# A change to a kernel

A Trainium2 kernel in raw Bass. Each change is traced through the code before it is run; then its result is given, and at the end why.

## The inputs

The reference program's inputs, by name, type and shape:

~~~text
L0_attn_x: float32 [8, 512, 128]
L0_attn_Wkqv: float32 [4, 128, 384]
L0_attn_Wm1: float32 [4, 128, 256]
L0_attn_bm1: float32 [4, 256]
L0_attn_Wm2: float32 [4, 128, 128]
L0_attn_bm2: float32 [4, 128]
L0_attn_gn_g: float32 [4, 128]
L0_attn_gn_b: float32 [4, 128]
L0_attn_Wf1: float32 [4, 128, 256]
L0_attn_bf1: float32 [4, 256]
L0_attn_Wf2: float32 [4, 256, 128]
L0_attn_bf2: float32 [4, 128]
L0_attn_ln_g: float32 [4, 128]
L0_attn_ln_b: float32 [4, 128]
L0_ffn_Wg: float32 [8, 128]
L0_ffn_We: float32 [8, 128, 128]
L0_ffn_be: float32 [8, 128]
~~~

## The kernel

This version passes the check below. Parts that the changes do not touch are left out, as marked.

~~~python
from contextlib import ExitStack
import concourse.bass as bass
from concourse import mybir
F32 = mybir.dt.float32
F32R = mybir.dt.float32r
ALU = mybir.AluOpType
ACT = mybir.ActivationFunctionType
AX = mybir.AxisListType
P = 128
EPS = 1e-5
AUG = P + 2
B1A, B1G, HALF_B1G, B2, GN_G, GN_B, BF1A, BF1B, BF2, LN_G, LN_B = range(11)
MIX, FEED, FINISH = slice(B1A, GN_G), slice(GN_G, LN_G), slice(LN_G, LN_B + 1)
def retention_moe(nc, x, Wkqv, Wm1, bm1, Wm2, bm2, gn_g, gn_b, Wf1, bf1, Wf2, bf2, ln_g, ln_b,
                  Wg, We, be, constants, out):
    NB, S, D = x.shape
    L = Wkqv.shape[0]
    E = Wg.shape[0]
    C = S // P
    ITEMS = NB * L
    CHUNKS = NB * C
    CE = C * E
    HALF = E // 2
    BATCH = NB // 2
    RC = BATCH * C
    assert D == P and C == 4 and ITEMS == CHUNKS and RC * E == P
    ctx = ExitStack()
    with ctx:
        def sb(name, *shape, dtype=F32):
            return ctx.enter_context(nc.sbuf_tensor(name, list(shape), dtype))
        def bank(name):
            return ctx.enter_context(nc.psum_tensor(name, [P, 512], F32))
        def sem(name):
            return ctx.enter_context(nc.semaphore(name))
# ... lines 35 to 55 left out
        expert_w = sb("expert_w", P, 2, E * D, dtype=F32R)
# ... lines 57 to 107 left out
        logits = sb("logits", P, CHUNKS, E)
# ... lines 109 to 114 left out
        both = sb("both", P, CHUNKS, E)
# ... lines 116 to 120 left out
        chunk_t = sb("chunk_t", P, 2, 2, P, dtype=F32R)
# ... lines 122 to 126 left out
        X1, X2, Y1, Y2, Z1, Z2 = (bank(b) for b in ("X1", "X2", "Y1", "Y2", "Z1", "Z2"))
        O = ctx.enter_context(nc.psum_tensor("O", [P, 2, 512], F32))
        X3, M1 = O[:, 0, :], O[:, 1, :]
        o_sums = O[:, :, 0:2 * AUG].rearrange("p b (c a) -> p b c a", c=2)
        def several(kind, names):
            return [kind(name) for name in names.split()]
        consts_in, kqv_in, wm1_in, wm2_in, wf_in, rows_in, gate_in, experts_in, be_in, bc_in, ones_set = several(
            sem, "consts_in kqv_in wm1_in wm2_in wf_in rows_in gate_in experts_in be_in bc_in ones_set")
        turned, turned_set, folded, folded_set, params_t, params_set, gate_t, gate_set, expert_t, expert_rounded, expert_set = several(
            sem, "turned turned_set folded folded_set params_t params_set gate_t gate_set expert_t expert_rounded expert_set")
        x_loaded = [sem(f"x_loaded{k}") for k in range(NB)]
        in_stats, in_aggr, in_var, in_rstd, xnt_set, bias_done, bias_set, stored = several(
            sem, "in_stats in_aggr in_var in_rstd xnt_set bias_done bias_set stored")
        logits_done, logits_set, route_turned, route_t_set, less_top, expo_set, route_set = several(
            sem, "logits_done logits_set route_turned route_t_set less_top expo_set route_set")
        best_set, ties_set, favour_set, choice_set, chosen_set, second_set, both_set, share_set, total_set, inverse_set = several(
            sem, "best_set ties_set favour_set choice_set chosen_set second_set both_set share_set total_set inverse_set")
        chunk_set, experts_a, experts_b, prod_a, prod_b, four_set, two_set, one_set, x_added = several(
            sem, "chunk_set experts_a experts_b prod_a prod_b four_set two_set one_set x_added")
        g_done, gram_done, scores_done, o_done = several(sem, "g_done gram_done scores_done o_done")
        gt_set, past_one, past_two, past_set, scores_set = several(sem, "gt_set past_one past_two past_set scores_set")
# ... lines 148 to 152 left out
        gn_done, y_set, f1a_done, f1b_done, gelu_a, gelu_b, f2_done, z_set = several(
            sem, "gn_done y_set f1a_done f1b_done gelu_a gelu_b f2_done z_set")
# ... lines 155 to 159 left out
        z_tok_set, ln_off_set, weights_set, b_rounded, b_set, f1_rounded, f1_set, ot_parts, y_rounded, y_rest, chunk_rounded = several(
            sem, "z_tok_set ln_off_set weights_set b_rounded b_set f1_rounded f1_set ot_parts y_rounded y_rest chunk_rounded")
        class Item:
            def __init__(self, n, layer, count):
                self.n, self.k, self.layer, self.layers, self.count = n, n % NB, layer, layer + 1, count
            last = property(lambda self: self.count(self.n))
            now = property(lambda self: self.count(self.n + 1))
            next = property(lambda self: self.count(self.n + 1 + NB))
        def slots(eng, numbers, slot, turn=None):
            counts = {}
            def count(items):
                if items not in counts:
                    counts[items] = items if turn is None else eng.snap(NB * turn + items)
                return counts[items]
            def at(j):
                if turn is None and not 0 <= j < ITEMS:
                    return None
                return Item(j, j // NB if turn is None else turn + j // NB, count)
            for n in numbers:
                slot(n, at)
        def full_slots(eng, slot):
            with eng.Fori(0, L - 1) as turn:
                slots(eng, range(3, 3 + NB), slot, turn)
            slots(eng, range(ITEMS - NB + 3, ITEMS + 3), slot)
        def last_layer(item):
            return isinstance(item.layer, int) and item.layer == L - 1
        turn_bank, fold_bank, in_bank = (X1, X2, Y1, Y2), (X3, M1, Z2, Z2), (Y1, Y2) + (X1, X2) * 3
        block = ctx.enter_context(nc.Block())
        @block.sync
        def _(sp):
            by_chunk = "(c p) d -> p c d"
            def load_x(k):
                sp.dma_start(x_in[:, k], x[k].rearrange(by_chunk, p=P)).then_inc(x_loaded[k], 16)
            sp.dma_start(const[:, :], constants).then_inc(consts_in, 16)
            load_x(0)
            sp.dma_start(kqv_raw[:, :, :], Wkqv.rearrange("l p n -> p l n")).then_inc(kqv_in, 16)
            load_x(1)
            sp.dma_start(wm1_raw[:, :, :], Wm1.rearrange("l p n -> p l n")).then_inc(wm1_in, 16)
            sp.dma_start(gate_rows[:, :], Wg).then_inc(gate_in, 16)
            first = 0
            for source, halves in ((bm1, 2), (bm2, 1), (gn_g, 1), (gn_b, 1), (bf1, 2), (bf2, 1), (ln_g, 1), (ln_b, 1)):
                for h in range(halves):
                    sp.dma_start(rows[first:first + L, :], source[:, h * D:(h + 1) * D]).then_inc(rows_in, 16)
                    first += L
            load_x(2)
            sp.dma_start(wm2_raw[:, :, :], Wm2.rearrange("l p n -> p l n")).then_inc(wm2_in, 16)
            for k in range(3, NB):
                load_x(k)
            sp.dma_start(wf1_raw[:, :, :], Wf1.rearrange("l p n -> p l n")).then_inc(wf_in, 16)
            sp.dma_start(wf2_raw[:, :, :, :], Wf2.rearrange("l (h p) n -> p l h n", h=2)).then_inc(wf_in, 16)
            sp.dma_start(expert_rows[:, :, :], We.rearrange("e o d -> o e d")).then_inc(experts_in, 16)
            sp.wait_ge(ones_set, 1)
            for j in range(P // E):
                sp.dma_start(expert_b[E * j:E * j + E, j % C], be).then_inc(be_in, 16)
            sp.dma_start(ln_bc[:, 0], ln_g.partition_broadcast(P)).then_inc(bc_in, 16)
            sp.dma_start(ln_bc[:, 1], ln_b.partition_broadcast(P)).then_inc(bc_in, 16)
            for k in range(NB):
                sp.wait_ge(result_set, k + 1)
                sp.dma_start(out[k].rearrange(by_chunk, p=P), x_in[:, k]).then_inc(stored, 16)
            sp.wait_ge(stored, 16 * NB)
        @block.tensor
        def _(pe):
            def product(dst, weights, moving):
                pe.matmul(dst, weights(0), moving(0), start=True, stop=False)
                pe.matmul(dst, weights(1), moving(0), start=False, stop=False)
                return pe.matmul(dst, weights(0), moving(1), start=False, stop=True)
            def turn_kqv(l):
                for j in range(3):
                    mm = pe.transpose(turn_bank[l][:, j * D:(j + 1) * D], kqv_raw[:, l, j * D:(j + 1) * D], ident)
                mm.then_inc(turned, 1)
            def fold(l):
                pe.wait_ge(turned_set, l + 1)
                if l == 3:
                    pe.wait_ge(folded_set, l)
                bank, w = fold_bank[l], kqv_t[:, l % 2]
                pe.matmul(bank[:, 0:D], w[:, D:2 * D], w[:, 0:D], start=True, stop=True)
                pe.matmul(bank[:, D:3 * D], w[:, 2 * D:], wm1_raw[:, l, :], start=True, stop=True).then_inc(folded, 1)
            def take_in(k, free):
                pe.wait_ge(ha_set, k + 1)
                if free:
                    pe.wait_ge(*free)
                for c in range(C):
                    mm = pe.transpose(in_bank[k][:, c * P:(c + 1) * P], ha[:, k, c, 0:D], ident)
                mm.then_inc(h_turned, 1)
            def ask_gate(k):
                pe.wait_ge(xnt_set, k + 1)
                for c in range(C):
                    i = k * C + c
                    mm = pe.matmul(Z1[:, i * E:(i + 1) * E], xnt[:, i, :], gate_w[:, :], start=True, stop=True)
                if k == NB - 1:
                    mm.then_inc(logits_done, 1)
            def bias_weights():
                pe.wait_ge(gt_set, 3)
                pe.wait_ge(past_set, 3)
                pe.wait_ge(prod_a, 1)
                pe.wait_ge(prod_b, 1)
                for batch in range(2):
                    mm = pe.transpose(X1[:, batch * P:(batch + 1) * P],
                                      route[:, batch * RC:(batch + 1) * RC, :].rearrange("p c e -> p (c e)"), ident)
                mm.then_inc(route_turned, 1)
            def route_biases():
                pe.wait_ge(route_t_set, 1)
                pe.wait_ge(be_in, 16 * (P // E))
                for k in range(NB):
                    if k >= 2:
                        pe.wait_ge(bias_set, k - 1)
                    batch, j = divmod(k, BATCH)
                    of = slice(j * CE, (j + 1) * CE)
                    pe.matmul((X1, X2)[k % 2][:, :], route_t[of, batch, :],
                              expert_b[of, :, :].rearrange("p c d -> p (c d)"),
                              start=True, stop=True).then_inc(bias_done, 1)
# ... lines 271 to 276 left out
            pe.wait_ge(gate_in, 16)
            pe.transpose(Z2[:, 0:E], gate_rows[:, :], ident[0:E, 0:E]).then_inc(gate_t, 1)
            take_in(0, None)
            fold(1)
            take_in(1, None)
            pe.wait_ge(gate_set, 1)
            ask_gate(0)
            pe.wait_ge(rows_in, 16 * 10)
            pe.transpose(Z2[:, 0:10 * L], rows[:, :], ident[0:10 * L, 0:10 * L]).then_inc(params_t, 1)
            pe.wait_ge(folded_set, 2)
            def slot(n, at):
                mine, mixing, feeding, finishing = at(n), at(n - 1), at(n - 2), at(n - 3)
                if mine:
                    k = mine.k
                    if k == 0:
                        pe.wait_ge(a_loaded, mine.layers)
                    pe.wait_ge(ht_set, mine.now)
                    if finishing:
                        pe.wait_ge(prod_a, finishing.now)
                    pe.matmul(X1[:, :], a_w[:, :], ht[:, k, :], start=True, stop=True).then_inc(g_done, 1)
                if mixing:
                    pe.wait_ge(o_set, mixing.now)
# ... lines 299 to 301 left out
                if mine:
                    pe.wait_ge(ha_set, mine.now)
                    if finishing:
                        pe.wait_ge(prod_b, finishing.now)
                    for c in range(C - 1):
                        mm = pe.matmul(X2[:, c * AUG:c * AUG + D + 1], ha[:, k, c, 0:D], ha[:, k, c, 0:D + 1],
                                       start=True, stop=True)
                    mm.then_inc(gram_done, 1)
                    pe.wait_ge(gt_set, mine.now)
                    for c in range(C):
                        mm = pe.matmul(X3[:, c * P:(c + 1) * P], ht[:, k, c * P:(c + 1) * P], gt[:, c * P:(c + 1) * P],
                                       start=True, stop=True)
                    mm.then_inc(scores_done, 1)
                if mixing:
# ... lines 316 to 319 left out
                    if feeding:
                        pe.wait_ge(gn_done, feeding.now)
                    product(Y1[:, :], lambda part: b_w[:, part, 0:D], lambda part: ot[:, part, :]).then_inc(a_done, 1)
                    product(Y2[:, :], lambda part: b_w[:, part, D:], lambda part: ot[:, part, :]).then_inc(gate_done, 1)
                if feeding:
                    pe.wait_ge(chunk_set, feeding.now)
                    if not mine:
                        pe.wait_ge(prod_a, finishing.now)
                    product(X1[:, :], lambda part: chunk_t[:, feeding.k % 2, part, :],
                            lambda part: expert_w[:, part, 0:HALF * D]).then_inc(experts_a, 1)
                if feeding:
                    if mine:
                        pe.wait_ge(past_set, mine.now)
                    else:
                        pe.wait_ge(prod_b, finishing.now)
                    product(X2[:, :], lambda part: chunk_t[:, feeding.k % 2, part, :],
                            lambda part: expert_w[:, part, HALF * D:]).then_inc(experts_b, 1)
                    if feeding.k == 0:
                        pe.wait_ge(feed_loaded, feeding.layers)
                        pe.wait_ge(f1_set, feeding.layers)
# ... lines 340 to 347 left out
                    pe.wait_ge(y_rest, feeding.now)
                    pe.matmul(Z2[:, :], f1_w[:, 0, D:], rest, start=False, stop=True).then_inc(f1b_done, 1)
                    pe.matmul(Z1[:, :], f1_w[:, 0, 0:D], rest, start=False, stop=True).then_inc(f1a_done, 1)
                if mixing:
                    pe.wait_ge(mixed_set, mixing.now)
                    pe.matmul(Y1[:, :], w2_w[:, :], mixed[:, :], start=True, stop=True).then_inc(mixed_done, 1)
                if feeding:
                    pe.wait_ge(gelu_b, feeding.now)
# ... lines 356 to 366 left out
                if mine:
                    pe.wait_ge(past_set, mine.now)
                    pe.wait_ge(scores_set, mine.now)
                    for c in range(C):
                        dst = o_sums[:, c // 2, c % 2, 0:D + 1]
# ... lines 372 to 377 left out
                if mixing:
                    pe.wait_ge(gn_parts, mixing.now)
                    pe.matmul(Y2[:, 0:1], mean_of[:, :], gn_p[:, :], start=True, stop=True).then_inc(gn_var, 1)
                if feeding:
                    if finishing and not last_layer(finishing):
# ... lines 383 to 385 left out
                        mm = pe.transpose(Z1[:, c * P:(c + 1) * P], zt[:, c * P:(c + 1) * P], ident)
                    mm.then_inc(z_turned, 1)
            slots(pe, [0], slot)
            take_in(2, (gt_set, 1))
            ask_gate(1)
            turn_kqv(2)
            take_in(3, (past_set, 1))
            pe.wait_ge(params_set, 1)
            fold(2)
            ask_gate(2)
            turn_kqv(3)
            take_in(4, (xnt_set, 3))
            fold(3)
            ask_gate(3)
            ask_gate(4)
            slots(pe, [1], slot)
            take_in(5, (past_set, 2))
            take_in(6, (gt_set, 2))
            ask_gate(5)
            take_in(7, (xnt_set, 6))
            ask_gate(6)
            pe.wait_ge(experts_in, 16)
            pe.wait_ge(xnt_set, NB)
            ask_gate(7)
            for e in range(E):
                mm = pe.transpose((X1, X2)[e // HALF][:, e % HALF * D:(e % HALF + 1) * D], expert_rows[:, e, :], ident)
            mm.then_inc(expert_t, 1)
            pe.wait_ge(expert_set, 1)
            slots(pe, [2], slot)
            bias_weights()
            route_biases()
            pe.wait_ge(bias_set, NB)
            full_slots(pe, slot)
        @block.scalar
        def _(act):
            def set_kqv(l):
                act.wait_ge(turned, l + 1)
                if l >= 2:
                    act.wait_ge(folded, l - 1)
                act.copy(kqv_t[:, l % 2], turn_bank[l][:, 0:3 * D]).then_inc(turned_set, 1)
            def set_folded(l):
                act.wait_ge(folded, l + 1)
                act.mul(a_all[:, l, :], fold_bank[l][:, 0:D], float(D) ** -0.5)
                act.copy(b_all[:, l, :], fold_bank[l][:, D:3 * D]).then_inc(folded_set, 1)
            def set_xnt(k):
                act.wait_ge(h_turned, k + 1)
                act.copy(ht[:, k, :], in_bank[k][:, :]).then_inc(ht_set, 1)
                act.copy(xnt[:, k * C:(k + 1) * C, :].rearrange("p c t -> p (c t)"), in_bank[k][:, :]).then_inc(xnt_set, 1)
            def stage_chunk(chunk, used=None):
                if used:
                    act.wait_ge(experts_b, used.now)
                    act.wait_ge(prod_b, used.now)
                act.copy(chunk_t[:, chunk.k % 2, 0, :], xnt[:, chunk.last, :]).then_inc(chunk_rounded, 1)
                act.copy(chunk_r[:, chunk.k % 2, :], route[:, chunk.last, :]).then_inc(weights_set, 1)
            def load_a(item):
                act.wait_ge(g_done, item.last)
                act.copy(a_w[:, :], a_all[:, item.layer, :]).then_inc(a_loaded, 1)
            def load_mix(item):
                act.wait_ge(*((gn_parts, item.last) if item.n else (wm2_in, 16)))
                act.copy(b_w[:, 0, :], b_all[:, item.layer, :]).then_inc(b_rounded, 1)
                act.mul(w2_w[:, :], wm2_raw[:, item.layer, :], 0.5)
                act.copy(mix_p[:, :], params[:, MIX, item.layer]).then_inc(mix_loaded, 1)
            def load_feed(item):
                act.wait_ge(*((z_set, item.last) if item.n else (wf_in, 32)))
                act.copy(f1_w[:, 0, :], wf1_raw[:, item.layer, :]).then_inc(f1_rounded, 1)
                act.copy(f2_w[:, :, :], wf2_raw[:, item.layer, :, :])
                act.copy(feed_p[:, :], params[:, FEED, item.layer]).then_inc(feed_loaded, 1)
            def slot(n, at):
# ... lines 454 to 477 left out
                if mixing:
                    if mixing.k == 0:
                        act.wait_ge(mix_loaded, mixing.layers)
                    act.wait_ge(a_done, mixing.now)
                    act.activation(a_in[:, :], Y1[:, :], ACT.Identity, bias=mix_p[:, 0:1]).then_inc(a_set, 1)
                    act.wait_ge(gate_done, mixing.now)
                    act.activation(tanh_g[:, :], Y2[:, :], ACT.Tanh, bias=mix_p[:, 2:3], scale=0.5).then_inc(tanh_set, 1)
                if feeding:
                    act.wait_ge(f1b_done, feeding.now)
                    act.activation(gelu[:, 1, :], Z2[:, :], ACT.Gelu, bias=feed_p[:, 3:4]).then_inc(gelu_b, 1)
                    act.wait_ge(f1a_done, feeding.now)
                    act.activation(gelu[:, 0, :], Z1[:, :], ACT.Gelu, bias=feed_p[:, 2:3]).then_inc(gelu_a, 1)
                if finishing:
                    act.wait_ge(ln_off_set, finishing.now)
# ... lines 492 to 494 left out
                        last = act.activation(norm[:, c, :], z_tok[:, c, :], ACT.Identity, bias=ln_off[:, c:c + 1],
                                              scale=ln_rstd[:, c:c + 1])
                    last.then_inc(norm_set, 1)
                if mixing and n > 1:
                    stage_chunk(mixing, finishing)
                if finishing and not last_layer(finishing):
                    k = finishing.k
# ... lines 502 to 521 left out
            act.wait_ge(gate_t, 1)
            act.copy(gate_w[:, :], Z2[:, 0:E]).then_inc(gate_set, 1)
            set_xnt(0)
            act.wait_ge(folded_set, 1)
            act.copy(a_w[:, :], a_all[:, 0, :]).then_inc(a_loaded, 1)
            set_folded(1)
# ... lines 528 to 531 left out
            act.mul(params[:, HALF_B1G, :], by_layer[:, B1G, :], 0.5)
            act.copy(params[:, B2:, :], by_layer[:, 2:, :]).then_inc(params_set, 1)
            act.wait_ge(params_set, 1)
            slots(act, [0], slot)
            set_xnt(2)
            set_kqv(2)
            set_xnt(3)
            set_folded(2)
            set_kqv(3)
            set_xnt(4)
            set_folded(3)
            act.wait_ge(folded_set, L)
            slots(act, [1], slot)
            for k in range(5, NB):
                set_xnt(k)
            act.wait_ge(expert_t, 1)
            for h, half in enumerate((X1, X2)):
                last = act.copy(expert_w[:, 0, h * HALF * D:(h + 1) * HALF * D], half[:, :])
            last.then_inc(expert_rounded, 1)
            act.wait_ge(less_top, 1)
            act.activation(expo[:, :, :], expo[:, :, :], ACT.Exp).then_inc(expo_set, 1)
            act.wait_ge(xnt_set, 1)
            act.wait_ge(route_set, 1)
            stage_chunk(Item(0, 0, int))
            slots(act, [2], slot)
            act.wait_ge(route_turned, 1)
            act.copy(route_t[:, :, :].rearrange("p b t -> p (b t)"), X1[:, 0:2 * P]).then_inc(route_t_set, 1)
            act.wait_ge(xnt_set, NB)
            full_slots(act, slot)
        @block.vector
        def _(dve):
# ... lines 563 to 566 left out
            def read_in(k):
                dve.wait_ge(x_loaded[k], 16)
                for c in range(C):
                    last = dve.bn_stats(in_st[:, k, c, :], x_in[:, k, c, :])
                last.then_inc(in_stats, 1)
                dve.wait_ge(in_stats, k + 1)
                for c in range(C):
                    last = dve.bn_aggr(in_mv[:, k, c, :], in_st[:, k, c, :])
                last.then_inc(in_aggr, 1)
                dve.wait_ge(in_aggr, k + 1)
                dve.tensor_scalar(in_v[:, k, :], in_mv[:, k, :, 1], EPS, None, ALU.add).then_inc(in_var, 1)
            def normalise_in(k):
                dve.wait_ge(in_rstd, k + 1)
                for c in range(C):
                    last = dve.tensor_scalar(ha[:, k, c, 0:D], x_in[:, k, c, :], in_mv[:, k, c, 0:1],
                                             in_r[:, k, c:c + 1], ALU.subtract, ALU.mult)
                last.then_inc(ha_set, 1)
            def route_all():
                one = (P, CHUNKS, E)
                preferences = preference.unsqueeze(1).to_broadcast(one)
                def wide(t):
                    return t.unsqueeze(2).to_broadcast(one)
                def choose(i, values):
                    dve.tensor_reduce(best[:, i, :], values[:, :, :], AX.X, ALU.max).then_inc(best_set, 1)
                    dve.wait_ge(best_set, i + 1)
                    dve.tensor_tensor(ties[:, i], values[:, :, :], wide(best[:, i, :]), ALU.is_ge).then_inc(ties_set, 1)
                    if i == 0:
                        dve.tensor_tensor(expo[:, :, :], values[:, :, :], wide(best[:, i, :]),
                                          ALU.subtract).then_inc(less_top, 1)
                    dve.wait_ge(ties_set, i + 1)
                    dve.tensor_tensor(favour[:, i], ties[:, i], preferences, ALU.mult).then_inc(favour_set, 1)
                    dve.wait_ge(favour_set, i + 1)
                    dve.tensor_reduce(choice[:, i, :], favour[:, i], AX.X, ALU.max).then_inc(choice_set, 1)
                    dve.wait_ge(choice_set, i + 1)
                    dve.tensor_tensor(chosen[:, i], preferences, wide(choice[:, i, :]), ALU.is_equal).then_inc(chosen_set, 1)
                    dve.wait_ge(chosen_set, i + 1)
                dve.wait_ge(logits_done, 1)
                dve.tensor_copy(logits[:, :, :].rearrange("p c e -> p (c e)"), Z1[:, 0:CHUNKS * E]).then_inc(logits_set, 1)
                dve.wait_ge(logits_set, 1)
                choose(0, logits)
                dve.scalar_tensor_tensor(second[:, :, :], chosen[:, 0], -3.0e38, logits[:, :, :],
                                         ALU.mult, ALU.add).then_inc(second_set, 1)
                dve.wait_ge(second_set, 1)
                choose(1, second)
                dve.tensor_tensor(both[:, :, :], chosen[:, 0], chosen[:, 1], ALU.add).then_inc(both_set, 1)
                dve.wait_ge(both_set, 1)
                dve.wait_ge(expo_set, 1)
                dve.tensor_tensor(share[:, :, :], both[:, :, :], expo[:, :, :], ALU.mult).then_inc(share_set, 1)
                dve.wait_ge(share_set, 1)
                dve.tensor_reduce(total[:, 0, :], share[:, :, :], AX.X, ALU.add).then_inc(total_set, 1)
                dve.wait_ge(total_set, 1)
                dve.reciprocal(total[:, 1, :], total[:, 0, :]).then_inc(inverse_set, 1)
                dve.wait_ge(inverse_set, 1)
                dve.tensor_tensor(route[:, :, :], share[:, :, :], wide(total[:, 1, :]), ALU.mult).then_inc(route_set, 1)
            def add_biases():
                for k in range(NB):
                    dve.wait_ge(bias_done, k + 1)
                    flat = x_in[:, k].rearrange("p c d -> p (c d)")
                    dve.tensor_tensor(flat, (X1, X2)[k % 2][:, :], flat, ALU.add).then_inc(bias_set, 1)
            def chunk_rest(chunk):
                dve.wait_ge(chunk_rounded, chunk.now)
                parts = chunk_t[:, chunk.k % 2]
                dve.tensor_tensor(parts[:, 1, :], xnt[:, chunk.last, :], parts[:, 0, :].bitcast(F32),
                                  ALU.subtract).then_inc(chunk_set, 1)
            def weigh(which, bank, done, chunk):
                dve.wait_ge(done, chunk.now)
                experts = slice(which * HALF, (which + 1) * HALF)
                weights = chunk_r[:, chunk.k % 2, experts].unsqueeze(2).to_broadcast((P, HALF, D))
                dve.tensor_tensor(prod[:, experts, :], bank.rearrange("p (e d) -> p e d", e=HALF), weights,
                                  ALU.mult).then_inc((prod_a, prod_b)[which], 1)
            def slot(n, at):
                mine, mixing, feeding, finishing = at(n), at(n - 1), at(n - 2), at(n - 3)
# ... lines 639 to 677 left out
                if mine:
# ... lines 679 to 681 left out
                    dve.tensor_tensor(past[:, 1, 0:D + 1], past[:, 0, 0:D + 1], X2[:, AUG:AUG + D + 1],
                                      ALU.add).then_inc(past_two, 1)
                    dve.wait_ge(past_two, mine.now)
                    dve.tensor_tensor(past[:, 2, 0:D + 1], past[:, 1, 0:D + 1], X2[:, 2 * AUG:2 * AUG + D + 1],
                                      ALU.add).then_inc(past_set, 1)
                if finishing:
                    dve.wait_ge(ones_set, 1)
# ... lines 689 to 696 left out
                if mine:
                    dve.wait_ge(scores_done, mine.now)
                    dve.tensor_tensor(scores[:, :].rearrange("p (c i) -> p c i", c=C),
                                      X3.rearrange("p (c i) -> p c i", c=C),
                                      causal.unsqueeze(1).to_broadcast((P, C, P)), ALU.mult).then_inc(scores_set, 1)
                if mixing:
                    if mixing.k == 0:
                        dve.wait_ge(mix_loaded, mixing.layers)
                    dve.wait_ge(a_set, mixing.now)
# ... lines 706 to 719 left out
                if mixing:
                    dve.wait_ge(mixed_done, mixing.now)
                    dve.bn_stats(gn_st[:, :], Y1[:, :]).then_inc(gn_stats, 1)
                if feeding:
                    if finishing:
                        dve.wait_ge(four_set, finishing.now)
                    dve.wait_ge(weights_set, feeding.now)
                    weigh(0, X1, experts_a, feeding)
                if mixing:
                    dve.wait_ge(ones_set, 1)
                    dve.wait_ge(gn_stats, mixing.now)
                    dve.bn_aggr(gn_mv[:, :], gn_st[:, :]).then_inc(gn_aggr, 1)
                    dve.wait_ge(gn_aggr, mixing.now)
                    dve.tensor_tensor(gn_m[:, :], gn_mv[:, 0:1], mix_p[:, 3:4], ALU.add).then_inc(gn_means, 1)
                if feeding:
                    weigh(1, X2, experts_b, feeding)
                if finishing:
                    x_chunk = x_in[:, :, :, :].rearrange("p k c d -> p (k c) d")[:, finishing.last, :]
# ... lines 738 to 743 left out
                if mixing:
                    dve.wait_ge(gn_mean, mixing.now)
                    dve.wait_ge(gn_means, mixing.now)
                    dve.tensor_scalar(gn_d[:, :], Y2[:, 0:1], -1.0, gn_m[:, 0:1], ALU.mult, ALU.add).then_inc(gn_dev, 1)
                    dve.tensor_scalar(gn_b2[:, :], Y2[:, 0:1], -1.0, mix_p[:, 3:4], ALU.mult, ALU.add)
                    dve.wait_ge(gn_dev, mixing.now)
                    dve.scalar_tensor_tensor(gn_p[:, :], gn_d[:, :], gn_d[:, 0:1], gn_mv[:, 1:2],
                                             ALU.mult, ALU.add).then_inc(gn_parts, 1)
                    if n > 1:
                        chunk_rest(mixing)
                if finishing and last_layer(finishing):
                    k = finishing.k
                    dve.wait_ge(ha_set, finishing.next)
                    dve.wait_ge(x_added, finishing.now)
                    dve.tensor_tensor(x_in[:, k], ha[:, k, :, 0:D], x_in[:, k], ALU.add).then_inc(result_set, 1)
            def take_in(sequences):
                for k in sequences:
                    read_in(k)
                    if k > sequences[0]:
                        normalise_in(k - 1)
                normalise_in(sequences[-1])
            take_in(range(2))
            slots(dve, [0], slot)
            take_in(range(2, 5))
            slots(dve, [1], slot)
            take_in(range(5, NB))
            dve.wait_ge(expert_rounded, 1)
            for h, half in enumerate((X1, X2)):
                cols = slice(h * HALF * D, (h + 1) * HALF * D)
                last = dve.tensor_tensor(expert_w[:, 1, cols], half[:, :], expert_w[:, 0, cols].bitcast(F32), ALU.subtract)
            last.then_inc(expert_set, 1)
            route_all()
            chunk_rest(Item(0, 0, int))
            slots(dve, [2], slot)
            add_biases()
            dve.wait_ge(bias_set, NB)
            full_slots(dve, slot)
        @block.gpsimd
        def _(pool):
            def slot(n, at):
                feeding, finishing = at(n - 2), at(n - 3)
                if feeding:
                    pool.wait_ge(gn_veps, feeding.now)
                    pool.tensor_tensor(gn_r[:, :], gn_v[:, :], minus_half[:, 0:1], ALU.pow).then_inc(gn_rstd, 1)
                if finishing:
                    pool.wait_ge(prod_a, finishing.now)
                    pool.wait_ge(prod_b, finishing.now)
                    pool.tensor_tensor(sum_four[:, :, :], prod[:, 0:4, :], prod[:, 4:8, :], ALU.add).then_inc(four_set, 1)
                    pool.wait_ge(four_set, finishing.now)
                    pool.tensor_tensor(sum_two[:, :, :], sum_four[:, 0:2, :], sum_four[:, 2:4, :], ALU.add).then_inc(two_set, 1)
                if finishing:
                    pool.wait_ge(two_set, finishing.now)
                    if finishing.n:
                        pool.wait_ge(x_added, finishing.last)
                    pool.tensor_tensor(sum_one[:, :], sum_two[:, 0, :], sum_two[:, 1, :], ALU.add).then_inc(one_set, 1)
                if feeding:
                    pool.wait_ge(y_rounded, feeding.now)
                    pool.tensor_tensor(y_parts[:, 1, :], y[:, feeding.k % 2, :], y_parts[:, 0, :].bitcast(F32),
                                       ALU.subtract).then_inc(y_rest, 1)
                if finishing:
                    k = finishing.k
                    pool.wait_ge(ln_veps, finishing.now)
                    pool.tensor_tensor(ln_rstd[:, :], ln_var[:, :], minus_half[:, :], ALU.pow).then_inc(ln_rs, 1)
                    if k == 0:
                        pool.wait_ge(finish_loaded, finishing.layers)
                    pool.wait_ge(norm_set, finishing.now)
                    weights = [ln_w[:, j, :].unsqueeze(1).to_broadcast((P, C, D)) for j in range(2)]
                    pool.tensor_tensor(scaled[:, :, :], norm[:, :, :], weights[0], ALU.mult).then_inc(scaled_set, 1)
                    pool.wait_ge(scaled_set, finishing.now)
                    pool.tensor_tensor(ha[:, k, :, 0:D], scaled[:, :, :], weights[1], ALU.add).then_inc(ha_set, 1)
            pool.wait_ge(ones_set, 1)
            for k in range(NB):
                pool.wait_ge(in_var, k + 1)
                pool.tensor_tensor(in_r[:, k, :], in_v[:, k, :], minus_half[:, :], ALU.pow).then_inc(in_rstd, 1)
            slots(pool, range(3), slot)
            full_slots(pool, slot)
_INS = ['x', 'Wkqv', 'Wm1', 'bm1', 'Wm2', 'bm2', 'gn_g', 'gn_b', 'Wf1', 'bf1', 'Wf2', 'bf2', 'ln_g', 'ln_b']
_NAMES = [f"L0_attn_{name}" for name in _INS] + ['L0_ffn_Wg', 'L0_ffn_We', 'L0_ffn_be']
def _constants(tokens, experts):
    import numpy as np
    rank = np.arange(P)
    norm = 1 + np.sqrt(np.arange(tokens, dtype=np.float32))
    preference = np.tile(experts - np.arange(experts), (P, 1))
    return np.concatenate([np.eye(P), rank[:, None] <= rank[None, :], norm.reshape(-1, P).T,
                           preference], 1).astype(np.float32)
def kernel(**inputs):
# ... lines 830 to 836 left out
    for name in _NAMES:
        a = _np.ascontiguousarray(inputs[name])
        arrays[f"in_{name}_dram"] = a
        args.append(nc.dram_tensor(f"in_{name}_dram", a.shape, _mybir.dt.from_np(a.dtype), kind="ExternalInput").ap())
    consts = _constants(x.shape[1], gate.shape[0])
    arrays["constants_dram"] = consts
    args.append(nc.dram_tensor("constants_dram", consts.shape, F32, kind="ExternalInput").ap())
    args.append(nc.dram_tensor("out_0_dram", x.shape, F32, kind="ExternalOutput").ap())
# ... lines 845 to 848 left out
~~~

## The check

Each version is built for the chip and then run in the instruction-level simulator with its race detector on. The run must end, and the outputs must be finite and agree with the reference within bounds. A version can fail by a data race, a semaphore race, a deadlock, NaN or inf, wrong values, a read of memory that it has not written, or a refusal by the build. The simulator fills memory that was never written with NaN and refuses most reads of bytes that still belong to an earlier tile.

## Change 1, to the kernel above

~~~diff
--- before.py
+++ after.py
@@ -183,7 +183,7 @@
             slots(eng, range(ITEMS - NB + 3, ITEMS + 3), slot)
         def last_layer(item):
             return isinstance(item.layer, int) and item.layer == L - 1
-        turn_bank, fold_bank, in_bank = (X1, X2, Y1, Y2), (X3, M1, Z2, Z2), (Y1, Y2) + (X1, X2) * 3
+        turn_bank, fold_bank, in_bank = (X1, X2, Z2, Z2), (X3, M1, Z2, Z2), (Y1, Y2) * 2 + (X1, X2) * 2
         block = ctx.enter_context(nc.Block())
         @block.sync
         def _(sp):
@@ -196,14 +196,15 @@
             load_x(1)
             sp.dma_start(wm1_raw[:, :, :], Wm1.rearrange("l p n -> p l n")).then_inc(wm1_in, 16)
             sp.dma_start(gate_rows[:, :], Wg).then_inc(gate_in, 16)
+            load_x(2)
+            load_x(3)
             first = 0
             for source, halves in ((bm1, 2), (bm2, 1), (gn_g, 1), (gn_b, 1), (bf1, 2), (bf2, 1), (ln_g, 1), (ln_b, 1)):
                 for h in range(halves):
                     sp.dma_start(rows[first:first + L, :], source[:, h * D:(h + 1) * D]).then_inc(rows_in, 16)
                     first += L
-            load_x(2)
             sp.dma_start(wm2_raw[:, :, :], Wm2.rearrange("l p n -> p l n")).then_inc(wm2_in, 16)
-            for k in range(3, NB):
+            for k in range(4, NB):
                 load_x(k)
             sp.dma_start(wf1_raw[:, :, :], Wf1.rearrange("l p n -> p l n")).then_inc(wf_in, 16)
             sp.dma_start(wf2_raw[:, :, :, :], Wf2.rearrange("l (h p) n -> p l h n", h=2)).then_inc(wf_in, 16)
@@ -224,13 +225,13 @@
                 pe.matmul(dst, weights(1), moving(0), start=False, stop=False)
                 return pe.matmul(dst, weights(0), moving(1), start=False, stop=True)
             def turn_kqv(l):
+                if l == 3:
+                    pe.wait_ge(folded_set, l)
                 for j in range(3):
                     mm = pe.transpose(turn_bank[l][:, j * D:(j + 1) * D], kqv_raw[:, l, j * D:(j + 1) * D], ident)
                 mm.then_inc(turned, 1)
             def fold(l):
                 pe.wait_ge(turned_set, l + 1)
-                if l == 3:
-                    pe.wait_ge(folded_set, l)
                 bank, w = fold_bank[l], kqv_t[:, l % 2]
                 pe.matmul(bank[:, 0:D], w[:, D:2 * D], w[:, 0:D], start=True, stop=True)
                 pe.matmul(bank[:, D:3 * D], w[:, 2 * D:], wm1_raw[:, l, :], start=True, stop=True).then_inc(folded, 1)
@@ -248,11 +249,13 @@
                     mm = pe.matmul(Z1[:, i * E:(i + 1) * E], xnt[:, i, :], gate_w[:, :], start=True, stop=True)
                 if k == NB - 1:
                     mm.then_inc(logits_done, 1)
+            def ask_experts(chunk):
+                pe.wait_ge(chunk_set, chunk.now)
+                for h, (bank, done) in enumerate(((X1, experts_a), (X2, experts_b))):
+                    product(bank[:, :], lambda part: chunk_t[:, chunk.k % 2, part, :],
+                            lambda part: expert_w[:, part, h * HALF * D:(h + 1) * HALF * D]).then_inc(done, 1)
             def bias_weights():
-                pe.wait_ge(gt_set, 3)
-                pe.wait_ge(past_set, 3)
-                pe.wait_ge(prod_a, 1)
-                pe.wait_ge(prod_b, 1)
+                pe.wait_ge(route_set, 1)
                 for batch in range(2):
                     mm = pe.transpose(X1[:, batch * P:(batch + 1) * P],
                                       route[:, batch * RC:(batch + 1) * RC, :].rearrange("p c e -> p (c e)"), ident)
@@ -283,7 +286,14 @@
             ask_gate(0)
             pe.wait_ge(rows_in, 16 * 10)
             pe.transpose(Z2[:, 0:10 * L], rows[:, :], ident[0:10 * L, 0:10 * L]).then_inc(params_t, 1)
+            take_in(2, (xnt_set, 1))
+            take_in(3, (xnt_set, 2))
             pe.wait_ge(folded_set, 2)
+            pe.wait_ge(params_set, 1)
+            def ask_gates(sequences):
+                for k in sequences:
+                    ask_gate(k)
+            meanwhile = {1: lambda: ask_gates(range(2, 5)), 2: lambda: ask_gates(range(5, NB))}
             def slot(n, at):
                 mine, mixing, feeding, finishing = at(n), at(n - 1), at(n - 2), at(n - 3)
                 if mine:
@@ -321,19 +331,16 @@
                         pe.wait_ge(gn_done, feeding.now)
                     product(Y1[:, :], lambda part: b_w[:, part, 0:D], lambda part: ot[:, part, :]).then_inc(a_done, 1)
                     product(Y2[:, :], lambda part: b_w[:, part, D:], lambda part: ot[:, part, :]).then_inc(gate_done, 1)
-                if feeding:
-                    pe.wait_ge(chunk_set, feeding.now)
-                    if not mine:
-                        pe.wait_ge(prod_a, finishing.now)
-                    product(X1[:, :], lambda part: chunk_t[:, feeding.k % 2, part, :],
-                            lambda part: expert_w[:, part, 0:HALF * D]).then_inc(experts_a, 1)
-                if feeding:
+                if n in meanwhile:
+                    meanwhile[n]()
+                if feeding and n > 2:
                     if mine:
                         pe.wait_ge(past_set, mine.now)
                     else:
+                        pe.wait_ge(prod_a, finishing.now)
                         pe.wait_ge(prod_b, finishing.now)
-                    product(X2[:, :], lambda part: chunk_t[:, feeding.k % 2, part, :],
-                            lambda part: expert_w[:, part, HALF * D:]).then_inc(experts_b, 1)
+                    ask_experts(feeding)
+                if feeding:
                     if feeding.k == 0:
                         pe.wait_ge(feed_loaded, feeding.layers)
                         pe.wait_ge(f1_set, feeding.layers)
@@ -386,35 +393,31 @@
                         mm = pe.transpose(Z1[:, c * P:(c + 1) * P], zt[:, c * P:(c + 1) * P], ident)
                     mm.then_inc(z_turned, 1)
             slots(pe, [0], slot)
-            take_in(2, (gt_set, 1))
+            take_in(4, (gt_set, 1))
             ask_gate(1)
-            turn_kqv(2)
-            take_in(3, (past_set, 1))
-            pe.wait_ge(params_set, 1)
-            fold(2)
-            ask_gate(2)
-            turn_kqv(3)
-            take_in(4, (xnt_set, 3))
-            fold(3)
-            ask_gate(3)
-            ask_gate(4)
+            pe.wait_ge(xnt_set, 5)
             slots(pe, [1], slot)
             take_in(5, (past_set, 2))
+            turn_kqv(2)
             take_in(6, (gt_set, 2))
-            ask_gate(5)
+            fold(2)
             take_in(7, (xnt_set, 6))
-            ask_gate(6)
+            turn_kqv(3)
+            fold(3)
+            pe.wait_ge(xnt_set, NB)
+            pe.wait_ge(folded_set, L)
+            slots(pe, [2], slot)
             pe.wait_ge(experts_in, 16)
-            pe.wait_ge(xnt_set, NB)
-            ask_gate(7)
+            pe.wait_ge(gt_set, 3)
+            pe.wait_ge(past_set, 3)
             for e in range(E):
                 mm = pe.transpose((X1, X2)[e // HALF][:, e % HALF * D:(e % HALF + 1) * D], expert_rows[:, e, :], ident)
             mm.then_inc(expert_t, 1)
             pe.wait_ge(expert_set, 1)
-            slots(pe, [2], slot)
             bias_weights()
             route_biases()
             pe.wait_ge(bias_set, NB)
+            ask_experts(Item(0, 0, int))
             full_slots(pe, slot)
         @block.scalar
         def _(act):
@@ -495,7 +498,7 @@
                         last = act.activation(norm[:, c, :], z_tok[:, c, :], ACT.Identity, bias=ln_off[:, c:c + 1],
                                               scale=ln_rstd[:, c:c + 1])
                     last.then_inc(norm_set, 1)
-                if mixing and n > 1:
+                if mixing and n > 2:
                     stage_chunk(mixing, finishing)
                 if finishing and not last_layer(finishing):
                     k = finishing.k
@@ -532,18 +535,20 @@
             act.mul(params[:, HALF_B1G, :], by_layer[:, B1G, :], 0.5)
             act.copy(params[:, B2:, :], by_layer[:, 2:, :]).then_inc(params_set, 1)
             act.wait_ge(params_set, 1)
+            set_xnt(2)
+            set_xnt(3)
             slots(act, [0], slot)
-            set_xnt(2)
+            set_xnt(4)
+            slots(act, [1], slot)
+            set_xnt(5)
             set_kqv(2)
-            set_xnt(3)
+            set_xnt(6)
             set_folded(2)
+            set_xnt(7)
             set_kqv(3)
-            set_xnt(4)
             set_folded(3)
             act.wait_ge(folded_set, L)
-            slots(act, [1], slot)
-            for k in range(5, NB):
-                set_xnt(k)
+            slots(act, [2], slot)
             act.wait_ge(expert_t, 1)
             for h, half in enumerate((X1, X2)):
                 last = act.copy(expert_w[:, 0, h * HALF * D:(h + 1) * HALF * D], half[:, :])
@@ -553,7 +558,7 @@
             act.wait_ge(xnt_set, 1)
             act.wait_ge(route_set, 1)
             stage_chunk(Item(0, 0, int))
-            slots(act, [2], slot)
+            stage_chunk(Item(1, 0, int))
             act.wait_ge(route_turned, 1)
             act.copy(route_t[:, :, :].rearrange("p b t -> p (b t)"), X1[:, 0:2 * P]).then_inc(route_t_set, 1)
             act.wait_ge(xnt_set, NB)
@@ -699,6 +704,8 @@
                     dve.tensor_tensor(scores[:, :].rearrange("p (c i) -> p c i", c=C),
                                       X3.rearrange("p (c i) -> p c i", c=C),
                                       causal.unsqueeze(1).to_broadcast((P, C, P)), ALU.mult).then_inc(scores_set, 1)
+                if n in meanwhile:
+                    meanwhile[n]()
                 if mixing:
                     if mixing.k == 0:
                         dve.wait_ge(mix_loaded, mixing.layers)
@@ -720,9 +727,8 @@
                 if mixing:
                     dve.wait_ge(mixed_done, mixing.now)
                     dve.bn_stats(gn_st[:, :], Y1[:, :]).then_inc(gn_stats, 1)
-                if feeding:
-                    if finishing:
-                        dve.wait_ge(four_set, finishing.now)
+                if feeding and n > 2:
+                    dve.wait_ge(four_set, finishing.now)
                     dve.wait_ge(weights_set, feeding.now)
                     weigh(0, X1, experts_a, feeding)
                 if mixing:
@@ -731,7 +737,7 @@
                     dve.bn_aggr(gn_mv[:, :], gn_st[:, :]).then_inc(gn_aggr, 1)
                     dve.wait_ge(gn_aggr, mixing.now)
                     dve.tensor_tensor(gn_m[:, :], gn_mv[:, 0:1], mix_p[:, 3:4], ALU.add).then_inc(gn_means, 1)
-                if feeding:
+                if feeding and n > 2:
                     weigh(1, X2, experts_b, feeding)
                 if finishing:
                     x_chunk = x_in[:, :, :, :].rearrange("p k c d -> p (k c) d")[:, finishing.last, :]
@@ -749,7 +755,7 @@
                     dve.wait_ge(gn_dev, mixing.now)
                     dve.scalar_tensor_tensor(gn_p[:, :], gn_d[:, :], gn_d[:, 0:1], gn_mv[:, 1:2],
                                              ALU.mult, ALU.add).then_inc(gn_parts, 1)
-                    if n > 1:
+                    if n > 2:
                         chunk_rest(mixing)
                 if finishing and last_layer(finishing):
                     k = finishing.k
@@ -762,21 +768,26 @@
                     if k > sequences[0]:
                         normalise_in(k - 1)
                 normalise_in(sequences[-1])
-            take_in(range(2))
+            meanwhile = {1: lambda: take_in([5])}
+            take_in(range(4))
             slots(dve, [0], slot)
-            take_in(range(2, 5))
+            take_in([4])
             slots(dve, [1], slot)
-            take_in(range(5, NB))
+            take_in([6, 7])
+            slots(dve, [2], slot)
+            route_all()
             dve.wait_ge(expert_rounded, 1)
             for h, half in enumerate((X1, X2)):
                 cols = slice(h * HALF * D, (h + 1) * HALF * D)
                 last = dve.tensor_tensor(expert_w[:, 1, cols], half[:, :], expert_w[:, 0, cols].bitcast(F32), ALU.subtract)
             last.then_inc(expert_set, 1)
-            route_all()
             chunk_rest(Item(0, 0, int))
-            slots(dve, [2], slot)
+            chunk_rest(Item(1, 0, int))
             add_biases()
             dve.wait_ge(bias_set, NB)
+            dve.wait_ge(weights_set, 1)
+            weigh(0, X1, experts_a, Item(0, 0, int))
+            weigh(1, X2, experts_b, Item(0, 0, int))
             full_slots(dve, slot)
         @block.gpsimd
         def _(pool):
~~~

### Trace

Step 1. The hunks, in order.
- Bank tuples: `turn_bank` (X1, X2, Z2, Z2); `in_bank` Y1, Y2, Y1, Y2, X1, X2, X1, X2.
- sync: x[2] and x[3] load earlier.
- `turn_kqv`/`fold`: the `folded_set` wait for l == 3 moves to the turn.
- `ask_experts` added; `bias_weights` trades four waits for `route_set`.
- PE prologue: `take_in` 2 and 3, a `params_set` wait, `meanwhile` = gates 2..4 in slot 1 and 5..7 in slot 2 (bank Z1).
- PE slot: the expert products run only for n > 2.
- PE main: slot 2 runs before the expert transposes; item 0's products come after the biases.
- ACT: `stage_chunk` for n > 2, items 0 and 1 staged by hand, `set_xnt` and `set_kqv` reordered, slot 2 earlier.
- DVE: `meanwhile` {1: take_in([5])}, weigh and `chunk_rest` for n > 2, slot 2 before `route_all`, item 0 weighed by hand.

Step 2. Sizes. `turn_bank` has four entries, so L = 4. From `ITEMS == CHUNKS` and C = 4, with eight `in_bank` entries, NB = 8 and CHUNKS = 32. From `RC * E == P` with RC = 16, E = 8 and HALF = 4. Logits occupy Z1[:, 0:256].

Step 3. Do the new input banks collide? `take_in(2, (xnt_set, 1))` writes Y1 after ACT's second copy of Y1 for k = 0, and k = 3 does the same for Y2 with `xnt_set` 2. k = 4 writes X1 after `gt_set` 1. `pe.wait_ge(xnt_set, 5)` precedes slot 1, so X1, Y1 and Y2 are read before slot 1 writes them. k = 5 (X2) waits `past_set` 2, k = 6 (X1) waits `gt_set` 2, k = 7 (X2) waits `xnt_set` 6. `pe.wait_ge(xnt_set, NB)` precedes slot 2. These accesses are ordered.

Step 4. Is Z2 safe for layers 2 and 3? The parameter transpose in Z2 is released by `params_set` 1. `turn_kqv(2)` writes Z2[:, 0:384], ACT copies it and raises `turned_set` to 3, and `fold(2)` waits for 3 before overwriting. ACT's `set_folded(2)` raises `folded_set` to 3, which `turn_kqv(3)` awaits. `fold(3)` waits `turned_set` 4, and `pe.wait_ge(folded_set, L)` precedes slot 2's use of Z2. The `kqv_t` halves are guarded by ACT's `folded` waits. The moved wait covers this bank.

Step 5. Could the new order deadlock? ACT alternates `set_xnt(5)`, `set_kqv(2)`, `set_xnt(6)`, `set_folded(2)`, `set_xnt(7)`, `set_kqv(3)`, `set_folded(3)`. PE issues take_in 5, turn 2, take_in 6, fold 2, take_in 7, turn 3, fold 3. Turn 3 needs `folded_set` 3, which ACT gives after `xnt` 6 and fold 2; nothing there waits on turn 3. DVE produces input 5 inside slot 1 and 6, 7 after it; Pool serves every `in_rstd` before its slots. PE's gates 2..4 in slot 1 need `xnt_set` 5, already awaited. After slot 2, DVE runs `route_all` and waits `expo_set`; ACT first needs `expert_t`, which PE gives after `gt_set` 3 and `past_set` 3, the first from ACT's finished slot 2, the second from DVE's. No cycle shows in the printed lines.

Step 6. Chunk counts. Items 0 and 1 are staged to halves 0 and 1, with `weights_set`, `chunk_rounded` and `chunk_set` reaching 2. In slot 3 `stage_chunk(item 2, item 0)` waits `experts_b` 1 and `prod_b` 1 before rewriting half 0. `ask_experts(Item(0, 0, int))` comes after `bias_set` 8, so X1 and X2 are free. DVE weighs item 0, giving `prod_a` and `prod_b` 1; slot 3 feeds item 1 behind `past_set` 4 and DVE's `four_set` 1. The counts agree.

Step 7. Is X1 free for `bias_weights`, which lost four waits? PE waits `expert_set` 1 first, after ACT and DVE have read X1 and X2, and the earlier `gt_set` 3 and `past_set` 3 waits stand before the expert transposes. `route_set` orders the read of `route`. Legal.

Step 8. Do the logits in Z1 survive until DVE reads them? The only printed reader is in `route_all`: `dve.wait_ge(logits_done, 1)` then `dve.tensor_copy(logits..., Z1[:, 0:CHUNKS * E])`. `logits_done` is raised by `ask_gate(7)`, now inside PE slot 2. DVE has no entry 2 in its `meanwhile`, and its `slots(dve, [2], slot)` runs before `route_all()`.

In slot 2, `feeding` is item 0. After the gates PE still executes, under plain `if feeding:`, the group that ends with `pe.matmul(Z1[:, :], f1_w[:, 0, 0:D], rest, start=False, stop=True).then_inc(f1a_done, 1)`, across all 512 columns. At the end of the slot come `pe.transpose(Z1[:, c * P:(c + 1) * P], zt...)` for c = 0..3, again all 512 columns. Before the change DVE ran `route_all` before its slot 2 and so had copied the logits first. That protection is gone.

Step 9. Is DVE's read at least ordered with the PE writes? DVE's last printed increment in slot 2 is `gn_parts` for item 1. PE waits `gn_parts`, issues the `gn_var` matmul, and only then reaches the Z1 transposes; so they come after DVE's increment. DVE, having raised `gn_parts`, has `chunk_rest` skipped by `n > 2`, goes into `route_all`, and its only wait is `logits_done` >= 1, met long before. That wait says nothing about the transposes. In the other direction, PE waits for neither `logits_set` nor `route_set` before them; `route_set` is first awaited in `bias_weights`, later. PE's lines 383 to 385 are partly left out, but any wait there on DVE's post-slot-2 work would have to be an old line, since no hunk adds one. In the old code `route_all` preceded slot 2 on DVE.

So a PE write and a DVE read of Z1 on all partitions are unordered. The Trainium skill's PSUM page says a TensorE write with a VectorE read of one bank and quadrant together raises a collision error, which is not arbitrated. Even without an overlap in time, the copy would deliver f1 sums or z values as logits, giving finite but wrong routing.

Step 10. Remaining places. The two `meanwhile` names are closures defined before the slot calls that use them. `take_in([5])` normalises 5 once and [6, 7] normalises 6 then 7, so `ha_set` counts stay in order. Loading x[2] and x[3] sooner uses their own semaphores.

Step 11. Weighing. No deadlock or unwritten read was found. The Z1 logits are both overwritten (wrong values, seen at the end) and read without order against the slot 2 z transposes (seen by the race detector during the run). The race is met first. Forecast: a data race on Z1 between PE and DVE, with wrong values as the fault behind it.

Verdict before the run: it fails with a data race (chance of passing: 4 in 100).

### Result

The version failed with a data race.

~~~text
PsumBankConflict: PSUM bank conflict (core 0): PE WRITE(Z1) and the earlier DVE READ(Z1) both use PSUM bank 4, partitions 0-31, and nothing orders them: the earlier instruction is DVE instruction #154 and engine PE is only synchronized with DVE instructions through #153.
Prior Instruction I-2439 : DVE TensorCopy wait:S[logits_done]>=1 out=[dt.float32@logits_set:[[256, 128], [1, 256]]] in=[dt.float32@Z1_set:[[512, 128], [1, 256]]]  update:S[logits_set]++1
Current Instruction I-355 :  PE Matmult wait:S[z_set]>=1 out=[dt.float32@Z1_set:[[512, 128], [1, 128]]] in=[dt.float32@const_set:[[268, 128], [1, 128]], dt.float32@zt_set:[[512, 128], [1, 128]]] start_tensor_calc=True stop_tensor_calc=True is_transpose=True tile_size=(128, 128) tile_position=(0, 0) 
~~~

## Trying a fix

Steps 8 and 9 found it: DVE instruction #154 is the TensorCopy of Z1[:, 0:256] raising `logits_set`; I-355 is the slot 2 z transpose, synchronized only through #153. The copy must move into slot 2, and PE must await it before any f1 write to Z1.

~~~diff
--- before.py
+++ after.py
@@ -250,4 +250,5 @@
                 if k == NB - 1:
                     mm.then_inc(logits_done, 1)
+                    pe.wait_ge(logits_set, 1)
             def ask_experts(chunk):
                 pe.wait_ge(chunk_set, chunk.now)
@@ -606,6 +607,4 @@
                     dve.tensor_tensor(chosen[:, i], preferences, wide(choice[:, i, :]), ALU.is_equal).then_inc(chosen_set, 1)
                     dve.wait_ge(chosen_set, i + 1)
-                dve.wait_ge(logits_done, 1)
-                dve.tensor_copy(logits[:, :, :].rearrange("p c e -> p (c e)"), Z1[:, 0:CHUNKS * E]).then_inc(logits_set, 1)
                 dve.wait_ge(logits_set, 1)
                 choose(0, logits)
@@ -769,5 +768,8 @@
                         normalise_in(k - 1)
                 normalise_in(sequences[-1])
-            meanwhile = {1: lambda: take_in([5])}
+            def save_logits():
+                dve.wait_ge(logits_done, 1)
+                dve.tensor_copy(logits[:, :, :].rearrange("p c e -> p (c e)"), Z1[:, 0:CHUNKS * E]).then_inc(logits_set, 1)
+            meanwhile = {1: lambda: take_in([5]), 2: save_logits}
             take_in(range(4))
             slots(dve, [0], slot)
~~~

DVE now copies the logits after `scores_set` in slot 2, and PE waits for that copy before the f1 group, so both the race and the overwrite close. The new wait could deadlock only if PE's `a_done` or `gate_done` products needed DVE work placed after the copy; DVE already waits `a_set` there, so this is unlikely. `logits_set` still reaches 1 once. The remaining risk is a second fault in the reordered expert and bias phase, which the stopped run never checked. Chance of passing: 85 in 100.

The patched version passed the check.

The pass confirms that the Z1 accesses are ordered and the outputs agree; it was not run on a chip. The patch cures the fault: the copy comes before its bank is reused, and PE waits for it before f1. No hunk was tested alone. "could deadlock only if" is too narrow: DVE work before the copy needing PE work after the wait would deadlock too. The judgement on deadlock also rested on left-out slot lines of PE, ACT and DVE; the pass settles it for the simulator. "must move" holds while the gates stay in slot 2 and Z1.

## Why change 1 failed

The deciding rule is that a bank's reader on another engine has to finish before the next writer of the same bank and quadrant starts, and that the writer's engine has to wait for it, directly or through a later increment that implies it. The PSUM page of the Trainium skill says to guard PSUM with semaphores by bank and quadrant; the message reports that the order is missing.

In the kernel before change 1, `route_all()` and `chunk_rest(Item(0, 0, int))` preceded DVE slot 2. PE's waits for `chunk_set` and for `past_set` 3, both ahead of the f1 products, therefore implied the copy.

A chip would be harmed by the failing version. DVE passes its `mixed_done` wait in slot 2 before it reaches the copy, and PE signals `mixed_done` after the f1 product. The logits are thus already overwritten when they are copied, and the routing is wrong on every schedule (not run). The PSUM page adds that a TensorE write meeting a VectorE read in one bank and quadrant raises a collision error.

The trace in hindsight. The trace reached the real cause. Steps 8 and 9 decided it and hold: the first shows the overwrite, the second that no printed PE wait covers the copy.

Some statements rested on left-out lines: in step 5, that `gt_set` comes from ACT; in steps 8 and 9, the loop header of the transposes, so "all 512 columns", and the absence of a useful wait there. The failed run settles the missing wait. The second fault, overwritten logits, is absent from the patched version, since the copy now precedes the f1 product. The pass also fits the closed doubts on `Z2`, the input banks and deadlock.

To carry over. When the producer or the reader of a PSUM bank's contents moves relative to code that reuses that bank, check that the writing engine awaits the reader's completion, directly or through a later increment, before the first reuse, and that the reader does not stand on its own queue behind work that needs that reuse.
